# A change to a kernel

A Trainium2 kernel in raw Bass. Each change is traced through the code before it is run; then its result is given, and at the end why.

## The inputs

From the reference program:

~~~python
kernel_name = 'mk_macaron_d1_jaxref_r8_4761d8'
_drawn_inputs = setup_inputs
def setup_inputs(seed: int=0):
    np.random.seed(seed)
    _w = jnp.asarray
    def _L0_attn_setup():
        import jax, jax.numpy as jnp
        import numpy as np
        B, S, D = (2, 256, 256)
        H = 16
        HD = D // H
        key = jax.random.key(seed)
        ks = jax.random.split(key, 6)
        s = 1.0 / np.sqrt(D)
        return {'inputs': jax.random.normal(ks[0], (B, S, D), dtype=jnp.float32), 'w_q': jax.random.normal(ks[1], (D, D), dtype=jnp.float32) * s, 'w_k': jax.random.normal(ks[2], (D, D), dtype=jnp.float32) * s, 'w_v': jax.random.normal(ks[3], (D, D), dtype=jnp.float32) * s, 'w_o': jax.random.normal(ks[4], (D, D), dtype=jnp.float32) * s, 'b_o': jax.random.normal(ks[5], (D,), dtype=jnp.float32) * 0.02}
    _L0_attn_in = _L0_attn_setup()
    def _L0_ffn_setup():
        import jax, jax.numpy as jnp
        import numpy as np
        NUM_EXPERTS = 8
        TOP_K = 2
        key = jax.random.key(seed)
        ks = jax.random.split(key, 5)
        B, L, D, H = (2, 256, 256, 512)
        return {'layer_input': jax.random.normal(ks[0], (B, L, D), jnp.float32), 'router_weight': jax.random.normal(ks[1], (NUM_EXPERTS, D), jnp.float32) * 0.02, 'w_in': jax.random.normal(ks[2], (NUM_EXPERTS, 2 * H, D), jnp.float32) * 0.02, 'w_out': jax.random.normal(ks[3], (NUM_EXPERTS, D, H), jnp.float32) * 0.02, 'bias': jax.random.normal(ks[4], (D,), jnp.float32) * 0.02}
    _L0_ffn_in = _L0_ffn_setup()
    _d = {'L0_attn_inputs': _L0_attn_in['inputs'], 'L0_attn_w_q': _L0_attn_in['w_q'], 'L0_attn_w_k': _L0_attn_in['w_k'], 'L0_attn_w_v': _L0_attn_in['w_v'], 'L0_attn_w_o': _L0_attn_in['w_o'], 'L0_attn_b_o': _L0_attn_in['b_o'], 'L0_ffn_router_weight': _L0_ffn_in['router_weight'], 'L0_ffn_w_in': _L0_ffn_in['w_in'], 'L0_ffn_w_out': _L0_ffn_in['w_out'], 'L0_ffn_bias': _L0_ffn_in['bias']}
    _x0 = _d['L0_attn_inputs']
    _d['L0_attn_inputs'] = jax.random.normal(jax.random.fold_in(jax.random.key(seed), 1), (4, 256, 256), dtype=_x0.dtype)
    del _x0
    return _d
def setup_inputs(seed=0):
    import zlib
    import numpy as np
    out = dict(_drawn_inputs(seed))
    spreads = {}
    factors = {'L0_attn_b_o': 2.732,
     'L0_ffn_router_weight': 3.912,
     'L0_ffn_w_in': 3.387,
     'L0_ffn_w_out': 3.394}
    for name, (base, spread) in spreads.items():
        noise = np.random.default_rng([zlib.crc32(name.encode()), seed]).standard_normal(out[name].shape)
        drawn = base * np.exp(spread * noise) if base else spread * noise
        out[name] = jnp.asarray(drawn.astype(out[name].dtype))
    for name, factor in factors.items():
        out[name] = (out[name] * factor).astype(out[name].dtype)
    return out
~~~

## The kernel

This version passes the check below. Parts that the changes do not touch are left out, as marked.

~~~python
from contextlib import ExitStack
import numpy as np
import concourse.bass as bass
from concourse import mybir
ALU = mybir.AluOpType
ACT = mybir.ActivationFunctionType
F32 = mybir.dt.float32
F16 = mybir.dt.float16
BF16 = mybir.dt.bfloat16
I32 = mybir.dt.int32
U32 = mybir.dt.uint32
F32R = mybir.dt.float32r
AX_X = mybir.AxisListType.X
P = 128
BATCH, SEQ, D = 4, 256, 256
T = BATCH * SEQ
TILES = T // P
DK = D // P
E, TOPK, H = 8, 2, 512
HK = H // P
HEADS, HD = 16, 16
HPC = P // HD
HPAIRS = HEADS // 2
CPAIRS = HPC // 2
SLAG = 2
BLOCKS = (TOPK * T + E * (P - 1)) // P
EVEN, ODD = (BLOCKS + 1) // 2, BLOCKS // 2
LAST = 2
# ... lines 29 to 31 left out
PE_ROWS = (((1, 1), (2, 1), (3, 1), (3, 0)), ((1, 1), (2, 1), (3, 1)))
DVE_ROWS = tuple(tuple((i, k) for i in range(T // P // 2) for k in range(TOPK) if (i, k) not in rows) for rows in PE_ROWS)
PAIRS = TOPK * TILES
NEG = -1.0e30
AHEAD = 4
FULL = TOPK * T // P
PEELED = 7
LOOPED = (BLOCKS - 2 - PEELED) // 2
AFTER = PEELED + 2 * LOOPED
EARLY = 3
# ... lines 42 to 47 stand in the diff
THIRDS = {2: (0, 2), 3: (2, 4), 4: (4, 6), 5: (6, 8)}
VSLOTS = 4
GROUPS = (range(0, TILES // 2), range(TILES // 2, TILES - 2), range(TILES - 2, TILES))
LBANK = (3, 7, 2)
# ... lines 52 to 62 left out
TPAIRS = TILES // 2
EPS = 1e-5
def build(nc, x_in, wq_in, wk_in, wv_in, wo_in, bo_in, wr_in, win_in, wout_in, bias_in, out):
    with ExitStack() as ctx:
        def sb(name, shape, dt=F32):
            return ctx.enter_context(nc.sbuf_tensor(name, shape, dt))
        def sem(name):
            return ctx.enter_context(nc.semaphore(name))
        bank = [ctx.enter_context(nc.psum_tensor(f"bank{i}", [P, 512], F32)) for i in range(8)]
        gate_dram = nc.dram_tensor("gate_scratch", (TOPK * T, 1), F32, kind="Internal").ap()
        xn_dram = nc.dram_tensor("xn_scratch", (T, D), F32, kind="Internal").ap()
        y_dram = nc.dram_tensor("y_scratch", (TOPK * T + BLOCKS * P, D), F32, kind="Internal").ap()
        w_hi = sb("w_hi", [P, E, DK, 2 * H], F32R)
        with ExitStack() as room:
            w_raw = room.enter_context(nc.sbuf_tensor("w_raw", [P, E, DK, 2 * H], F32))
        w_lo = sb("w_lo", [P, E, DK, 2 * H], F32R)
        with ExitStack() as room:
            slot_hot = [room.enter_context(nc.sbuf_tensor(f"slot_hot{k}", [P, TILES, P], F32R)) for k in range(LAST)]
        with ExitStack() as room:
            def room_sb(name, shape, dt=F32):
                return room.enter_context(nc.sbuf_tensor(name, shape, dt))
            v = room_sb("v", [P, TILES, HEADS, 3 * HD], BF16)
            v_rest = [room_sb(f"v_rest{u}", [P, HEADS, HD]) for u in range(VSLOTS)]
            with ExitStack() as inner_room:
                k_head = [inner_room.enter_context(nc.sbuf_tensor(f"k_head{u}", [P, 2, 2, SEQ], F32R)) for u in range(KSLOTS)]
            xnT_late = room_sb("xnT_late", [P, DK, T])
            wq, wk, wv, wo = [room_sb(name, [P, DK, D]) for name in ("wq", "wk", "wv", "wo")]
        w_out = sb("w_out", [P, E, HK, D])
        ctxT = wv
        xT_hi = [sb(f"xT_hi{u}", [P, DK, P], F32R) for u in range(2)]
        xT_lo = [sb(f"xT_lo{u}", [P, DK, P], F32R) for u in range(2)]
        q_hi, q_lo = xT_hi, xT_lo
        with ExitStack() as room:
            pT = [room_sb(f"pT{u}", [P, 2 * 3 * 2, P], F16) for u in range(2)]
            ctxv = room_sb("ctxv", [P, 2, HEADS, HD])
            room_sb("xnT_place", [P, DK, T])
            parts = [room_sb(f"parts{u}", [P, 2, 3 * 2, P], F16) for u in range(2)]
            k_hi = room_sb("k_hi", [P, DK, SEQ], F32R)
            k_lo = room_sb("k_lo", [P, DK, SEQ], F32R)
        with ExitStack() as room:
            room_sb("block_place", [P, 2 * 2 * D + 2 * H])
            gT_hi = room_sb("gT_hi", [P, HK, P], F32R)
            gT_lo = room_sb("gT_lo", [P, HK, P], F32R)
            wo_hi = [room_sb(f"wo_hi{u}", [P, HK, D], F32R) for u in range(2)]
            wo_lo = room_sb("wo_lo", [P, HK, D], F32R)
            gated_last = [room_sb(f"gated_last{part}", [P, D], F32R) for part in range(2)]
        with ExitStack() as room:
            gated_before = [room_sb("gated_before0", [P, D], F32R), room_sb("y_place", [P, D]),
                            room_sb("gated_before1", [P, D], F32R)]
        gated_rows = [gated_before[0::2], gated_last]
        arena = sb("arena", [P, 2 * 2 * D + 2 * H + 2 * HK * P + 3 * HK * D + 2 * D])
        def view(base, at, shape, dt=F32, names="abc"):
            words = int(np.prod(shape)) // (1 if dt in (F32, F32R) else 2)
            v = base[:, at:at + words]
            if dt != F32:
                v = v.bitcast(dt)
            if len(shape) > 1:
                dims = names[:len(shape)]
                v = v.rearrange(f"p ({' '.join(dims)}) -> p {' '.join(dims)}", **dict(zip(dims[1:], shape[1:])))
            return v, at + words
        w_out_words = w_out[:, :, :, :].rearrange("p e c d -> p (e c d)")
        xn, at = view(arena, 0, [TILES, D])
        xn_late = view(arena, at, [TILES, D])[0]
        xnT, at = view(arena, at, [DK, T])
        row_hot, at_hot = view(arena, at, [PAIRS, P], F16)
        blk_hot, at_hot = view(arena, at_hot, [PAIRS, BLOCKS + 1], F16)
        blk_pair, at_hot = view(arena, at_hot, [PAIRS, BLOCKS + 1], F16)
        xb, y = [None] * 2, [None] * 2
        at = 0
        for i in range(2):
            xb[i], at = view(arena, at, [D])
            y[i], at = view(arena, at, [D])
        sa, at = view(arena, at, [H])
# ... lines 136 to 142 stand in the diff
        ident = sb("ident", [P, P])
        ident_b = sb("ident_b", [P, P], BF16)
        neg_mask = sb("neg_mask", [P, P], BF16)
        before = sb("before", [P, P], F16)
        ones = sb("ones", [P, P], F16)
# ... lines 148 to 151 left out
        row_nos = sb("row_nos", [P, P], F16)
        blk_nos = sb("blk_nos", [P, BLOCKS + 1], F16)
        pair_id = sb("pair_id", [P, PAIRS, 2], F16)
# ... lines 155 to 157 left out
        x = sb("x", [P, TILES, D])
# ... lines 159 to 163 left out
        best_expert = sb("best_expert", [P, TILES, E], U32)
        choice = sb("choice", [P, TOPK, TILES, E])
        chosen = sb("chosen", [P, TILES, E], F16)
        gap = sb("gap", [P, TILES])
# ... lines 168 to 174 stand in the diff
        slot_token = sb("slot_token", [P, LAST, TILES])
        over_edge = sb("over_edge", [P, E, E])
        n_blocks = sb("n_blocks", [P, E])
        first_block = sb("first_block", [P, E])
        end_block = sb("end_block", [P, E])
        placed = sb("placed", [P, TOPK, TILES, E])
# ... lines 181 to 187 left out
        pair_i = sb("pair_i", [P, BLOCKS], I32)
        empty = sb("empty", [P, BLOCKS])
        scatter_row = sb("scatter_row", [P, BLOCKS], I32)
        gather_row = sb("gather_row", [P, BLOCKS], I32)
# ... lines 192 to 208 left out
        y_loaded = [sem(f"y_loaded{i}") for i in range(TPAIRS)]
# ... lines 210 to 230 left out
        plan_ready = sem("plan_ready")
# ... lines 232 to 260 left out
        v_rest_ready = sem("v_rest_ready")
        v_second_ready = sem("v_second_ready")
        v_ready = sem("v_ready")
# ... lines 264 to 271 left out
        tail_max_done = sem("tail_max_done")
        head_max_done = sem("head_max_done")
        head_probs_ready = sem("head_probs_ready")
# ... lines 275 to 281 stand in the diff
        ctx_ready = sem("ctx_ready")
        ctxT_done = sem("ctxT_done")
        ctxT_ready = sem("ctxT_ready")
# ... lines 285 to 287 left out
        block = ctx.enter_context(nc.Block())
        def logits_bank(t):
            return bank[LBANK[[t in tiles for tiles in GROUPS].index(True)]]
        def after_first(f, j, n):
            return f or not isinstance(j, int) or j >= n
        def y_bank(j):
            return 1 if isinstance(j, int) and j == BLOCKS - 1 else 6
        def reach(eng, signal, count):
            if not isinstance(count, int) or count > 0:
                eng.wait_ge(signal, count)
        def sweep(eng, step):
            step(0, False, True)
            with eng.Fori(1, BATCH) as b:
                step(b, True, True)
            step(BATCH, True, False)
        def steps_of(new):
            return range(HPAIRS if new else SUM_STEP)
        def divide(eng, b):
            eng.wait_ge(inv_ready, b)
            eng.wait_ge(ctx_summed, b * 2)
            for qt in range(2):
                ins = eng.tensor_tensor(ctxv[:, qt, :, :], ctxv[:, qt, :, :],
                                        bc(inv_sum[:, qt, :], 2, [P, HEADS, HD]), ALU.mult)
            ins.then_inc(ctx_ready, 1)
        def bc(ap, axis, shape):
            return ap.unsqueeze(axis).to_broadcast(shape)
# ... lines 314 to 321 stand in the diff
                rows = slice(2 * i, 2 * i + 2)
                sp.dma_start(x[:, rows, :], x_rows[:, rows, :]).then_inc(x_loaded[i], 16)
            sp.dma_start(wr[:, :, :], wr_in.rearrange("(k p) e -> p k e", p=P)).then_inc(router_loaded, 16)
            def load_w_out(e):
                sp.dma_start(w_out[:, e, :, :], wout_in[e].rearrange("(k p) n -> p k n", p=P)).then_inc(wout_loaded[e], 16)
            def pass_on_w_out():
                for e in range(E):
                    sp.wait_ge(wout_loaded[e], 32)
                    sp.sem_inc(wout_ready)
            def load_w_in(e):
                sp.dma_start(w_raw[:, e, :, :], win_in[e].rearrange("(k p) n -> p k n", p=P)).then_inc(win_loaded[e], 16)
# ... lines 333 to 337 left out
            for parity in range(2):
                sp.wait_ge(gathered[parity], 16)
            load_w_out(2)
            for e in range(EARLY + 1, E):
                load_w_in(e)
                load_w_out(e - 1)
                sp.wait_ge(win_loaded[e - 1], 16)
            load_w_out(E - 1)
# ... lines 346 to 355 stand in the diff
                if f:
                    for g in range(BATCH * HPAIRS):
                        turn_parts(g)
                    sp.wait_ge(logits_done, 2 * len(GROUPS))
                    for e in range(E):
                        if e == E // 2:
                            sp.wait_ge(gathered[0], 16 * (EVEN + 1))
                            sp.wait_ge(gathered[1], 16 * (ODD + 1))
                        load_w_out(e)
                    pass_on_w_out()
                sp.wait_ge(slots_ready, f + 1)
                sp.dma_start(gate_rows, gate[:, :, :]).then_inc(gates_stored, 16)
                sp.wait_ge(rows_zeroed, 16 * LAST * (f + 1))
                sp.wait_ge(scattered[0], 16 * S_EVEN * (f + 1))
# ... lines 370 to 376 stand in the diff
                        sp.dma_start(dst[:, :, :], src.rearrange("(k p) n -> p k n", p=P)).then_inc(attn_w_loaded, 16)
            for i in range(0, TILES, 2):
                sp.wait_ge(x_added, TILES + i + 2)
                sp.dma_start(out_rows[:, i:i + 2, :], x[:, i:i + 2, :]).then_inc(out_stored, 16)
            sp.wait_ge(out_stored, 16 * TPAIRS)
        @block.gpsimd
        def _(pool):
            steps = [0]
            def then(ins):
                steps[0] += 1
                ins.then_inc(const_step, 1)
                pool.wait_ge(const_step, steps[0])
            def iota(t, pattern, base, mult):
                then(pool.iota(t, pattern, base=base, channel_multiplier=mult, allow_small_or_imprecise_dtypes=True))
# ... lines 391 to 404 left out
            iota(block_edge[:, :], [[P, E]], 0, 0)
            then(pool.memset(block_edge[:, 0:1], -1.0))
            then(pool.memset(expert_before[:, :, :], 1.0))
            select(expert_before[:, :, :], [[1, E], [-1, E]], 0, 0, ALU.is_gt, 0.0)
            inverse_root(0, 0)
            iota(block_no[:, :], [[1, BLOCKS]], 0, 0)
            inverse_root(0, 1)
            iota(col[:, :], [[1, P]], 0, 0)
            inverse_root(0, 2)
# ... lines 414 to 420 stand in the diff
            then(pool.memset(neg_mask[:, :], 0.0))
            select(neg_mask[:, :], [[-1, P]], 0, 1, ALU.is_ge, NEG)
            then(pool.tensor_copy(ident_b[:, :], ident[:, :]))
            then(pool.memset(head_mask[:, :], 1.0))
            select(head_mask[:, :], [[-HD, HPC]], 0, 1, ALU.is_ge, 0.0)
            select(head_mask[:, :], [[HD, HPC]], HD - 1, -1, ALU.is_ge, 0.0)
            assert steps[0] == CONSTS
            def add_bias(phase, b, first=0, pairs=TPAIRS):
                pool.wait_ge(xn_ready, TILES * phase + 2 * (first + pairs))
                rows = x[:, 2 * first:2 * (first + pairs), :]
                pool.tensor_tensor(rows, rows, bc(b[:, :], 1, [P, 2 * pairs, D]), ALU.add).then_inc(bias_added, pairs)
# ... lines 432 to 456 left out
            def mark_tokens(f, k, half):
                if half == 0:
                    pool.wait_ge(wo_lo_ready, f * BLOCKS + FULL - 1 + LAST)
                for t in range(half * TILES // 2, (half + 1) * TILES // 2):
                    ins = pool.tensor_scalar(slot_hot[k][:, t, :], col[:, :], slot_token[:, k, t:t + 1], None, ALU.is_equal)
                ins.then_inc(slot_hot_ready, 1)
            def ffn(f):
                pool.wait_ge(plan_ready, f + 1)
                pool.wait_ge(xn_stored, 16 * (f + 1))
                if f:
                    for i in range(TPAIRS):
                        pool.wait_ge(y_loaded[i], 16)
# ... lines 469 to 473 left out
                for j in range(SCATTERED):
# ... lines 475 to 479 left out
                    elif j == SCATTERED // 2 + 2:
                        pool.wait_ge(gates_gathered, 16 * LAST * (f + 1))
                        pool.tensor_tensor(slot_gate[:, :], slot_gate[:, :], live[:, :], ALU.mult).then_inc(slot_gate_ready, 1)
# ... lines 483 to 491 left out
            def mask_keys(b, s):
# ... lines 493 to 497 left out
                for part, (k, ready) in enumerate(((k_hi, k_hi_ready), (k_lo, k_lo_ready))):
                    pool.wait_ge(ready, chunks)
                    for hh in range(2):
                        h = 2 * p + hh
                        ins = pool.tensor_tensor(k_head[s % KSLOTS][:, part, hh, :], k[:, c, :].bitcast(F32),
                                                 head_mask[:, h % HPC:h % HPC + 1].to_broadcast([P, SEQ]), ALU.mult)
                ins.then_inc(k_head_ready, 1)
# ... lines 505 to 517 left out
        def _(act):
            def turn_out(phase, pairs=range(TPAIRS)):
                to = xnT_late if phase == 2 else xnT
                for pair in pairs:
                    act.wait_ge(xnT_in_psum, 4 * phase + pair + 1)
                    act.activation(to[:, :, pair * 256:(pair + 1) * 256],
                                   bank[pair % 2][:, :].rearrange("p (k t) -> p k t", k=DK), ACT.Copy)\
                        .then_inc(xnT_ready, 1)
            def scale_rows(f):
# ... lines 527 to 533 stand in the diff
                act.activation(w_hi[:, e, half, :], w_raw[:, e, half, :], ACT.Copy).then_inc(w_hi_ready, 1)
            def copy_xT(f, j, u):
                act.wait_ge(xT_in_psum, f * BLOCKS + j + 1)
                if after_first(f, j, 2):
                    act.wait_ge(b_done, f * BLOCKS + j - 1)
                act.activation(xT_hi[u][:, :, :], bank[5][:, 0:D].rearrange("p (k t) -> p k t", k=DK), ACT.Copy)\
# ... lines 540 to 561 left out
            def copy_y(f, j, u, scatters_before):
# ... lines 563 to 565 left out
                if isinstance(j, int) and j == 1:
                    act.wait_ge(rows_zeroed, 16 * LAST * (f + 1))
                act.activation(y[u][:, :], bank[6][:, 0:D], ACT.Copy).then_inc(y_copied, 1)
# ... lines 569 to 574 left out
            def ffn(f):
                if f == 0:
                    turn_out(0, range(TPAIRS - 1))
                if f:
                    for n, t in enumerate(GROUPS[2]):
                        act.wait_ge(xnT_in_psum, 4 * 2 + TPAIRS + n)
                        act.activation(xnT_late[:, :, t * P:(t + 1) * P],
                                       bank[1 - n][:, 0:D].rearrange("p (k t) -> p k t", k=DK), ACT.Copy).then_inc(xnT_ready, 1)
# ... lines 583 to 592 left out
                act.activation(e1[:, :], gap[:, :], ACT.Exp).then_inc(e1_ready, 1)
# ... lines 594 to 602 left out
                act.wait_ge(plan_ready, f + 1)
# ... lines 604 to 633 left out
            def chunk(b, c):
                act.wait_ge(qk_done, b * DK + (c + 1))
                reach(act, head_scored, b * HPAIRS + (CPAIRS * (c + 1) - HPAIRS))
                act.activation(k_hi[:, c, :], bank[7][:, SEQ:2 * SEQ], ACT.Copy).then_inc(k_hi_ready, 1)
                act.activation(q_hi[c][:, :, :], bank[7][:, 0:SEQ].rearrange("p (q t) -> p q t", q=2), ACT.Copy,
                               scale=1.0 / SEQ ** 0.5).then_inc(qk_hi_ready, 1)
            def exps(b, s, tail):
# ... lines 641 to 652 left out
                for hh in range(2):
                    h = 2 * p + hh
                    keys = bank[2 + u][:, P * hh:P * (hh + 1)]
                    act.activation(keys, keys, ACT.Exp, bias=neg_max[u][:, 0, hh:hh + 1],
# ... lines 657 to 669 stand in the diff
                    if old and s == OUT_STEP:
                        act.wait_ge(ctxT_done, b)
                        act.activation(ctxT[:, :, :], bank[7][:, :].rearrange("p (k t) -> p k t", k=DK), ACT.Copy,
                                       scale=1.0 / P_SCALE).then_inc(ctxT_ready, 1)
                    if old if s < SLAG + 1 else new:
                        high(b, s)
                    if old if s < SLAG else new:
                        exps(b, s, True)
                    if not old and s == 0:
# ... lines 679 to 685 left out
                    if s in VALUES and not old:
                        first, last = VALUES[s]
                        for t in range(first, last + 1):
                            if t < last:
                                act.wait_ge(v_done, t + 1)
                                act.activation(v[:, t, :, 0:HD],
                                               bank[VBANK[t]][:, 0:D].rearrange("p (h d) -> p h d", h=HEADS),
                                               ACT.Copy).then_inc(v_first_ready, 1)
                            if s == 1 and t == first:
                                turn_out(1, (3,))
                            if t > first:
                                act.wait_ge(v_rest_ready, t)
                                act.activation(v[:, t - 1, :, HD:2 * HD], v_rest[(t - 1) % VSLOTS][:, :, :], ACT.Copy)\
                                    .then_inc(v_second_ready, 1)
            def finish():
                turn_out(2, (0, 1))
                for qt in range(2):
                    act.wait_ge(ctxT_done, BATCH + qt)
                    act.activation(ctxT[:, :, qt * P:(qt + 1) * P], bank[OBANK[qt]][:, 0:D].rearrange("p (k t) -> p k t", k=DK),
                                   ACT.Copy, scale=1.0 / P_SCALE).then_inc(ctxT_ready, 1)
# ... lines 706 to 711 left out
        def _(dve):
            steps = [0]
            def mark(ins):
                steps[0] += 1
                ins.then_inc(route_step, 1)
                return steps[0]
            def then(ins):
                dve.wait_ge(route_step, mark(ins))
            def measure(phase, i):
                two = slice(2 * i, 2 * i + 2)
# ... lines 722 to 727 left out
                dve.tensor_scalar(var_eps[:, two], mv[:, two, 1], EPS, None, ALU.add).then_inc(var_ready, 1)
            def scale(phase, i):
# ... lines 730 to 740 left out
            def split_low(e):
                for half in range(DK):
                    dve.wait_ge(w_hi_ready, DK * e + half + 1)
                    dve.tensor_tensor(w_lo[:, e, half, :], w_raw[:, e, half, :], w_hi[:, e, half, :].bitcast(F32),
                                      ALU.subtract).then_inc(w_lo_ready, 1)
            def best_of(f, n):
                dve.wait_ge(logits_done, len(GROUPS) * f + n + 1)
                for i in GROUPS[n]:
                    ins = dve.max(best[:, i, :], logits_bank(i)[:, i * E:(i + 1) * E])
                return mark(ins)
            def choose(n, best_at):
                tiles = GROUPS[n]
                dve.wait_ge(route_step, best_at)
                for i in tiles:
                    ins = dve.max_index(best_expert[:, i, :], best[:, i, :], logits_bank(i)[:, i * E:(i + 1) * E])
# ... lines 756 to 761 left out
            def route(f):
# ... lines 763 to 766 left out
                dve.tensor_tensor(gap[:, :], best[:, :, 1], best[:, :, 0], ALU.subtract).then_inc(gap_ready, 1)
# ... lines 768 to 812 left out
                then(one_hot(blk_hot, slice(0, PAIRS), block_twice, blk_nos))
                dve.tensor_tensor(blk_pair[:, :, :].rearrange("p q (n b) -> p q n b", b=2),
                                  blk_hot[:, :, :].rearrange("p q (n b) -> p q n b", b=2),
                                  bc(pair_id[:, :, :], 2, [P, PAIRS, (BLOCKS + 1) // 2, 2]), ALU.mult).then_inc(hot_ready, 1)
# ... lines 817 to 819 left out
                dve.wait_ge(route_step, past_at)
                then(dve.tensor_reduce(block_expert_f[:, :], past[:, :, :], AX_X, ALU.add))
                dve.tensor_scalar(block_expert[:, :], block_expert_f[:, :], float(E - 1), None, ALU.min)
# ... lines 823 to 829 stand in the diff
            def weigh_slots(f):
# ... lines 831 to 838 stand in the diff
                                         bc(tile_edge[:, :], 1, each), ALU.mult, ALU.subtract).then_inc(slots_ready, 1)
            def copy_xT_low(f, j, u):
                dve.wait_ge(xT_hi_ready, f * BLOCKS + j + 1)
                if after_first(f, j, 2):
                    dve.wait_ge(b_done, f * BLOCKS + j - 1)
                dve.tensor_tensor(xT_lo[u][:, :, :], bank[5][:, 0:D].rearrange("p (k t) -> p k t", k=DK),
                                  xT_hi[u][:, :, :].bitcast(F32), ALU.subtract).then_inc(xT_lo_ready, 1)
            def expert(j):
                return dve.value_load(block_expert[0:1, bass.ds(j, 1)], min_val=0, max_val=E - 1)
            def split_out_low(f, j, u, e):
# ... lines 849 to 851 left out
                dve.tensor_tensor(wo_lo[:, :, :], w_out[:, bass.ds(e, 1), :, :].rearrange("p o c d -> p (o c) d"),
                                  wo_hi[u][:, :, :].bitcast(F32), ALU.subtract).then_inc(wo_lo_ready, 1)
            def copy_gT_low(f, j):
                dve.wait_ge(gT_hi_ready, f * BLOCKS + j + 1)
                dve.tensor_tensor(gT_lo[:, :, :], bank[4][:, :].rearrange("p (c t) -> p c t", c=HK),
                                  gT_hi[:, :, :].bitcast(F32), ALU.subtract).then_inc(gT_lo_ready, 1)
            def gated(f, j, u):
# ... lines 859 to 862 left out
                dve.tensor_tensor(g[:, :], sa[:, :], bank[2 + u][:, :], ALU.mult).then_inc(g_done, 1)
            def add_half_bias(f, i):
                dve.wait_ge(bias_loaded, 32)
                dve.wait_ge(xn_ready, TILES * 2 * f + 2 * i + 2)
                two = x[:, 2 * i:2 * i + 2, :]
                dve.scalar_tensor_tensor(two, bc(bias_row[:, :], 1, [P, 2, D]), 0.5, two, ALU.mult, ALU.add)\
                    .then_inc(bias_added, 1)
            def gate_y_low(f, j):
                k = j - SCATTERED
                dve.wait_ge(gated_hi_ready, f * LAST + k + 1)
                dve.scalar_tensor_tensor(gated_rows[k][1][:, :], bank[y_bank(j)][:, 0:D], slot_gate[:, k:k + 1],
                                         gated_rows[k][0][:, :].bitcast(F32), ALU.mult, ALU.subtract).then_inc(gated_lo_ready, 1)
            def add_rows(f, i, k):
                dve.wait_ge(y_loaded[i], 16 * (f + 1))
                n = DVE_ROWS[f].index((i, k))
# ... lines 878 to 884 stand in the diff
                before = [n + 1 for n, (pair, k) in enumerate(DVE_ROWS[f]) if pair == i]
                if before:
                    dve.wait_ge(rows_added, f * len(DVE_ROWS[0]) + max(before))
                dve.wait_ge(spread_done, TPAIRS * f + i + 1)
                two = x[:, 2 * i:2 * i + 2, :].rearrange("p i d -> p (i d)")
                dve.tensor_tensor(two, two, bank[ACC_BANK[i]][:, :], ALU.add).then_inc(x_added, 2)
            def settle_all(f):
                settle(f, 0)
                for i in range(TPAIRS):
# ... lines 894 to 902 left out
                    if f == 0:
                        two = slice(2 * i, 2 * i + 2)
# ... lines 905 to 910 left out
                        dve.tensor_scalar(var_eps[:, two], mv[:, two, 1], EPS, None, ALU.add).then_inc(var_ready, 1)
# ... lines 912 to 958 left out
            def chunk(b, c):
# ... lines 960 to 962 left out
                dve.scalar_tensor_tensor(q_lo[c][:, :, :], bank[7][:, 0:SEQ].rearrange("p (q t) -> p q t", q=2),
                                         1.0 / SEQ ** 0.5, q_hi[c][:, :, :].bitcast(F32),
                                         ALU.mult, ALU.subtract).then_inc(qk_ready, 1)
            def maxima(b, s, tail):
                g = b * HPAIRS + (s - SLAG)
                u = s % 2
                if tail:
                    dve.wait_ge(tail_scored, g + 1)
                    reach(dve, tail_probs_ready, g * 2 - 2)
                    dve.tensor_reduce(neg_max[u][:, 1, :], bank[u][:, :].rearrange("p (h k) -> p h k", h=2),
                                      AX_X, ALU.max, negate=True).then_inc(tail_max_done, 1)
                else:
                    dve.wait_ge(head_scored, g + 1)
                    dve.tensor_reduce(neg_max[u][:, 0, :], bank[2 + u][:, 0:2 * P].rearrange("p (h k) -> p h k", h=2),
# ... lines 977 to 988 stand in the diff
                for qt in range(2):
                    dve.tensor_reduce(ctxv[:, qt, :, :], bank[5 + qt][:, :].rearrange("p (h w d) -> p h d w", w=2, d=HD),
                                      AX_X, ALU.add).then_inc(ctx_summed, 1)
# ... lines 992 to 997 left out
            def measure_batch(b):
                dve.wait_ge(attn_added, b + 2)
                for t in (2 * b, 2 * b + 1):
                    ins = dve.bn_stats(stats[:, t, :], x[:, t, :])
                ins.then_inc(stats_done, 1)
            def sum_up(first, pairs):
                dve.wait_ge(stats_done, first + pairs)
                tiles = slice(2 * first, 2 * (first + pairs))
                for t in range(2 * first, 2 * (first + pairs)):
                    ins = dve.bn_aggr(mv[:, t, :], stats[:, t, :])
                then(ins)
                dve.tensor_scalar(var_eps[:, tiles], mv[:, tiles, 1], EPS, None, ALU.add).then_inc(var_ready, pairs)
            def step(b, old, new):
                for s in steps_of(new):
# ... lines 1012 to 1032 left out
                    if s in VALUES and not old:
                        for t in range(*VALUES[s]):
                            dve.wait_ge(v_first_ready, t + 1)
                            reach(dve, v_ready, t + 1 - VSLOTS)
                            dve.tensor_tensor(v_rest[t % VSLOTS][:, :, :],
                                              bank[VBANK[t]][:, 0:D].rearrange("p (h d) -> p h d", h=HEADS),
                                              v[:, t, :, 0:HD], ALU.subtract).then_inc(v_rest_ready, 1)
                    if s in THIRDS and not old:
                        for t in range(*THIRDS[s]):
                            dve.wait_ge(v_second_ready, t + 1)
                            dve.tensor_tensor(v[:, t, :, 2 * HD:3 * HD], v_rest[t % VSLOTS][:, :, :], v[:, t, :, HD:2 * HD],
                                              ALU.subtract).then_inc(v_ready, 1)
# ... lines 1045 to 1050 left out
            def finish():
                dve.wait_ge(pv_done, BATCH * HEADS)
                for qt in range(2):
                    dve.tensor_reduce(ctxv[:, qt, :, :], bank[5 + qt][:, :].rearrange("p (h w d) -> p h d w", w=2, d=HD),
                                      AX_X, ALU.add).then_inc(ctx_summed, 1)
                    if qt == 0:
                        dve.reciprocal(inv_sum[:, :, :], row_sum[:, BATCH - 1, :, :]).then_inc(inv_ready, 1)
                        dve.wait_ge(inv_ready, BATCH)
                    dve.wait_ge(ctx_summed, 2 * (BATCH - 1) + qt + 1)
# ... lines 1060 to 1062 left out
                for qt, t in enumerate(GROUPS[2]):
                    dve.wait_ge(o_done, BATCH + qt)
                    dve.tensor_tensor(x[:, t, :], x[:, t, :], bank[OBANK[qt]][:, 0:D], ALU.add).then_inc(attn_added, 1)
                    dve.wait_ge(attn_added, BATCH + 1 + qt)
                    ins = dve.bn_stats(stats[:, t, :], x[:, t, :])
                ins.then_inc(stats_done, 1)
# ... lines 1069 to 1076 left out
        def _(pe):
# ... lines 1078 to 1080 left out
            def turn(phase, pairs=range(TPAIRS)):
                source = xn_late if phase == 2 else xn
                for pair in pairs:
# ... lines 1084 to 1086 left out
                    for k in range(DK):
                        for i in range(2):
                            at = k * 256 + i * P
# ... lines 1090 to 1092 left out
            def score_experts(f, pairs):
                source = xnT_late if f else xnT
# ... lines 1095 to 1168 left out
            def spread(f, j):
                k = j - SCATTERED
                pe.wait_ge(slot_hot_ready, 2 * (f * LAST + k + 1))
                pe.wait_ge(gated_lo_ready, f * LAST + k + 1)
                last_of = [k == LAST - 1 and all(pair != i for pair, _ in PE_ROWS[f]) for i in range(TPAIRS)]
                for i in range(TPAIRS):
                    for t in (2 * i, 2 * i + 1):
                        for part, rows in enumerate(gated_rows[k]):
                            last = pe.matmul(acc(t), slot_hot[k][:, t, :], rows[:, :], start=(k == 0 and part == 0 and t % 2 == 0),
                                             stop=(last_of[i] and part == 1 and t % 2 == 1), skip_group_check=True)
                    if last_of[i]:
                        last.then_inc(spread_done, 1)
            def acc(t):
                return bank[ACC_BANK[t // 2]][:, t % 2 * D:(t % 2 + 1) * D]
            def add_scaled(f):
                for n, (i, k) in enumerate(PE_ROWS[f]):
# ... lines 1185 to 1191 stand in the diff
            def ffn(f):
                if f == 0:
                    for pair in range(TPAIRS):
                        turn(0, (pair,))
# ... lines 1196 to 1218 left out
                pe.wait_ge(plan_ready, f + 1)
# ... lines 1220 to 1277 left out
            def scores(b, s, tail):
                g = b * HPAIRS + (s - SLAG)
                c, u = (s - SLAG) % HPAIRS // CPAIRS, s % 2
                keys = k_head[s % KSLOTS]
                mask = bc(neg_mask[:, :], 1, [P, 2, P])
                if tail:
                    if (s - SLAG) % CPAIRS == 0:
                        pe.wait_ge(qk_ready, b * DK + (c + 1 - (DK if s < SLAG else 0)))
                    pe.wait_ge(k_head_ready, g + 1)
                    reach(pe, low_ready, g * 2 - 3)
                    to = bank[u][:, :].rearrange("p (h k) -> p h k", h=2)
                else:
                    reach(pe, low_ready, g * 2 - 2)
                    to = bank[2 + u][:, 0:2 * P].rearrange("p (h k) -> p h k", h=2)
                width = SEQ if tail else P
                for n, (q, part) in enumerate(((q_hi[c], 0), (q_hi[c], 1), (q_lo[c], 0))):
                    pe.matmul(to, q[:, 1 if tail else 0, :], keys[:, part, :, 0:width], start=(n == 0), stop=False)
                pe.matmul(to[:, :, width - P:width], ident_b[:, :], mask, start=False, stop=True)\
                    .then_inc(tail_scored if tail else head_scored, 1)
# ... lines 1297 to 1304 stand in the diff
                    for i, (qt, kt) in ((4 + hh, (0, 0)), (2 * hh, (1, 0)), (2 * hh + 1, (1, 1))):
                        rows = v[:, bass.ds(b * 2 + (kt - 2 * ago), 1), h, :]
                        to = bank[5 + qt]
                        pe.matmul(to[:, both], turned[:, i, :], rows[:, :, 0:2 * HD], start=(kt == 0), stop=False)
                        pe.matmul(to[:, second], turned[:, i, :], rows[:, :, 2 * HD:3 * HD], start=False, stop=False)
                        last = pe.matmul(to[:, both], turned[:, 6 + i, :], rows[:, :, 0:2 * HD], start=False, stop=(kt == qt))
                    last.then_inc(pv_done, 1)
            def turn_context(b, new):
                pe.wait_ge(ctx_ready, b)
                if new:
# ... lines 1315 to 1327 left out
            def step(b, old, new):
                for s in steps_of(new):
                    if old and s == OUT_STEP + 1:
                        project_out(b)
                    if old if s < SLAG else new:
                        scores(b, s, True)
                    if not new and s >= SLAG:
                        pe.wait_ge(attn_added, BATCH)
                        warm(WARM_END, 7)
                    if not new and s == SUM_STEP - 1:
                        turn(2, (0,))
                    if old and s == OUT_STEP:
                        turn_context(b, new)
                    if new and s in CHUNK_STEP:
                        chunk(b, CHUNK_STEP.index(s))
                    if not old and s == SLAG + 1:
                        pe.wait_ge(v_rest_ready, 1)
                    if old if s < SLAG else new:
                        scores(b, s, False)
                    if old if s < SLAG + 3 else new:
                        if s == SLAG + 3:
                            if old:
                                pe.wait_ge(ctx_summed, b * 2)
                            else:
                                pe.wait_ge(v_rest_ready, TILES)
                                pe.wait_ge(v_ready, 2)
                        weigh(b, s)
                    if not old and s == 0:
                        turn(1, (1, 2))
                        pe.wait_ge(xnT_ready, TPAIRS + 2)
                    if not old and s == 1:
                        values(0, 1)
                        turn(1, (3,))
                        values(1, 2)
                        pe.wait_ge(xnT_ready, 2 * TPAIRS)
                    elif s in VALUES and not old:
                        values(*VALUES[s])
                if not old:
                    pe.wait_ge(v_ready, TILES)
            def turn_half(qt):
                pe.wait_ge(ctx_ready, BATCH + qt)
# ... lines 1369 to 1372 left out
            def project_half(qt):
                pe.wait_ge(ctxT_ready, BATCH + qt)
# ... lines 1375 to 1378 left out
            def finish():
# ... lines 1380 to 1388 left out
                pe.wait_ge(attn_added, BATCH + 1)
# ... lines 1390 to 1394 left out
def kernel(**inputs):
    import concourse.bacc as bacc
    from concourse.bass_utils import run_bass_kernel_spmd
    def lay(name, turned=False):
# ... lines 1399 to 1413 left out
    ins = [nc.dram_tensor(f"in_{n}", a.shape, F32, kind="ExternalInput").ap() for n, a in arrays.items()]
# ... lines 1415 to 1417 left out
~~~

## The check

Each version is built for the chip and then run in the instruction-level simulator with its race detector on. The run must end, and the outputs must be finite and agree with the reference within bounds. A version can fail by a data race, a semaphore race, a deadlock, NaN or inf, wrong values, a read of memory that it has not written, or a refusal by the build. The simulator fills memory that was never written with NaN and refuses most reads of bytes that still belong to an earlier tile.

## Change 1, to the kernel above

~~~diff
--- before.py
+++ after.py
@@ -42,6 +42,7 @@
 CONSTS = 24
 IDENT_CONSTS = 3
 KSLOTS = 2
+TURNS = 4
 P_SCALE = 2.0 ** 15
 VBANK = (3, 4, 5, 6, 5, 6, 5, 6)
 VALUES = {1: (0, 2), 2: (2, 4), 3: (4, 6), 4: (6, 8)}
@@ -136,7 +137,13 @@
         g, at = view(arena, at, [H])
         y_experts = TOPK * TILES // HK
         assert LAST + y_experts <= SCATTERED - FULL + 1 and LAST * TILES * P <= (SCATTERED - LAST * 2 - FULL + 1) * HK * D
-        y_in = view(w_out_words, LAST * HK * D, [TOPK, TILES, D])[0]
+        y_in = view(w_out_words, LAST * HK * D, [TILES, TOPK, D])[0]
+        at = E * HK * D - (TURNS - 2) * 2 * 2 * 3 * P
+        for u in range(2, TURNS):
+            more, at = view(w_out_words, at, [2 * 3 * 2, P], F16)
+            pT.append(more)
+            more, at = view(w_out_words, at, [2, 3 * 2, P], F16)
+            parts.append(more)
         wr = sb("wr", [P, DK, E])
         bias_row = sb("bias_row", [P, D])
         bo = sb("bo", [P, D])
@@ -168,7 +175,7 @@
         e1 = sb("e1", [P, TILES])
         den = sb("den", [P, TILES])
         unread = sb("unread", [P, TILES])
-        gate = sb("gate", [P, TOPK, TILES])
+        gate = sb("gate", [P, TILES, TOPK])
         tile_edge = sb("tile_edge", [P, TILES])
         live = sb("live", [P, LAST])
         slot_gate = sb("slot_gate", [P, LAST])
@@ -275,7 +282,7 @@
         tail_probs_ready = sem("tail_probs_ready")
         high_ready = sem("high_ready")
         low_ready = sem("low_ready")
-        pT_ready = [sem(f"pT_ready{u}") for u in range(2)]
+        pT_ready = [sem(f"pT_ready{u}") for u in range(TURNS)]
         pv_done = sem("pv_done")
         inv_ready = sem("inv_ready")
         ctx_summed = sem("ctx_summed")
@@ -314,8 +321,8 @@
         x_rows = x_in.rearrange("b (j p) d -> p (b j) d", p=P)
         out_rows = out.rearrange("b (j p) d -> p (b j) d", p=P)
         xn_rows = xn_dram.rearrange("(p i) d -> p i d", p=P)
-        gate_rows = gate_dram.rearrange("(k p i) o -> p k (i o)", p=P, k=TOPK)
-        y_rows = y_dram[0:TOPK * T, :].rearrange("(k p i) d -> p k i d", p=P, k=TOPK)
+        gate_rows = gate_dram.rearrange("(p i k) o -> p i (k o)", p=P, k=TOPK)
+        y_rows = y_dram[0:TOPK * T, :].rearrange("(p i k) d -> p i k d", p=P, k=TOPK)
         @block.sync
         def _(sp):
             for i in range(TPAIRS):
@@ -346,10 +353,10 @@
             for dst, src in ((bias_row, bias_in), (bo, bo_in)):
                 sp.dma_start(dst[:, :], src.partition_broadcast(P)).then_inc(bias_loaded, 16)
             def turn_parts(g):
-                u = g % 2
+                u = g % TURNS
                 sp.wait_ge(low_ready, g * 2 + 2)
-                if g > 1:
-                    sp.wait_ge(pv_done, g * 2 - 2)
+                if g >= TURNS:
+                    sp.wait_ge(pv_done, (g - TURNS) * 2 + 2)
                 sp.dma_start(pT[u][:, :, :], parts[u][:, :, :, :].rearrange("p a t k -> p (a t k)"), transpose=True)\
                     .then_inc(pT_ready[u], 16)
             for f in range(2):
@@ -370,7 +377,7 @@
                 sp.wait_ge(scattered[1], 16 * S_ODD * (f + 1))
                 for i in range(TPAIRS):
                     two = slice(2 * i, 2 * i + 2)
-                    sp.dma_start(y_in[:, :, two, :], y_rows[:, :, two, :]).then_inc(y_loaded[i], 16)
+                    sp.dma_start(y_in[:, two, :, :], y_rows[:, two, :, :]).then_inc(y_loaded[i], 16)
                 if f == 0:
                     sp.wait_ge(wo_lo_ready, BLOCKS)
                     for dst, src in ((wq, wq_in), (wk, wk_in), (wv, wv_in), (wo, wo_in)):
@@ -414,7 +421,7 @@
             iota(tile_edge[:, :], [[1, TILES]], 0, 0)
             then(pool.tensor_scalar(tile_edge[:, :], tile_edge[:, :], 1.0 / TILES, None, ALU.mult))
             inverse_root(0, 3)
-            iota(pair_id[:, :, :].rearrange("p (k i) b -> p k i b", k=TOPK), [[T, TOPK], [1, TILES], [0, 2]], 1, TILES)
+            iota(pair_id[:, :, :].rearrange("p (k i) b -> p k i b", k=TOPK), [[1, TOPK], [TOPK, TILES], [0, 2]], 1, TOPK * TILES)
             iota(row_nos[:, :], [[1, P]], 0, 0)
             iota(blk_nos[:, :], [[1, BLOCKS + 1]], 0, 0)
             iota(trash_id[:, :], [[P, BLOCKS]], TOPK * T + 1, 1)
@@ -527,7 +534,7 @@
                 for i, k in PE_ROWS[f]:
                     act.wait_ge(y_loaded[i], 16 * (f + 1))
                     for t in (2 * i, 2 * i + 1):
-                        ins = act.activation(y_in[:, k, t, :], y_in[:, k, t, :], ACT.Copy, scale=gate[:, k, t:t + 1])
+                        ins = act.activation(y_in[:, t, k, :], y_in[:, t, k, :], ACT.Copy, scale=gate[:, t, k:k + 1])
                     ins.then_inc(y_scaled, 1)
             def split_high(e, half):
                 act.wait_ge(win_loaded[e], 16)
@@ -657,13 +664,13 @@
                                    accum_out=row_sum[:, bass.ds(batch, 1), 0, h:h + 1]).then_inc(head_probs_ready, 1)
             def high(b, s):
                 g = b * HPAIRS + (s - SLAG - 1)
-                u = (s - 1) % 2
-                reach(act, pT_ready[u], b * (16 * HPAIRS // 2) + (s - SLAG - 1) // 2 * 16)
+                u, turn = (s - SLAG - 1) % 2, (s - SLAG - 1) % TURNS
+                reach(act, pT_ready[turn], b * (16 * HPAIRS // TURNS) + (s - SLAG - 1) // TURNS * 16)
                 act.wait_ge(tail_probs_ready, g * 2 + 2)
-                act.activation(parts[u][:, 0, 0:4, :], bank[u][:, :].rearrange("p (t k) -> p t k", t=4), ACT.Copy,
+                act.activation(parts[turn][:, 0, 0:4, :], bank[u][:, :].rearrange("p (t k) -> p t k", t=4), ACT.Copy,
                                scale=P_SCALE).then_inc(high_ready, 1)
                 act.wait_ge(head_probs_ready, g * 2 + 2)
-                act.activation(parts[u][:, 0, 4:6, :], bank[2 + u][:, 0:2 * P].rearrange("p (t k) -> p t k", t=2), ACT.Copy,
+                act.activation(parts[turn][:, 0, 4:6, :], bank[2 + u][:, 0:2 * P].rearrange("p (t k) -> p t k", t=2), ACT.Copy,
                                scale=P_SCALE).then_inc(high_ready, 1)
             def step(b, old, new):
                 for s in steps_of(new):
@@ -823,7 +830,8 @@
                 dve.wait_ge(pairs_done, f + 1)
                 pair_of = bank[7][:, 0:BLOCKS]
                 then(dve.tensor_scalar(pair_i[:, :], pair_of, 1.0, 1.0, ALU.max, ALU.subtract))
-                dve.tensor_scalar(gather_row[:, :], pair_i[:, :], T - 1, None, ALU.bitwise_and).then_inc(plan_ready, 1)
+                dve.tensor_scalar(gather_row[:, :], pair_i[:, :], TOPK.bit_length() - 1, None, ALU.logical_shift_right)\
+                    .then_inc(plan_ready, 1)
                 then(dve.scalar_tensor_tensor(empty[:, :], pair_of, 0.0, trash_id[:, :], ALU.is_equal, ALU.mult))
                 dve.scalar_tensor_tensor(scatter_row[:, :], pair_of, 1.0, empty[:, :], ALU.subtract, ALU.add)\
                     .then_inc(scatter_ready, 1)
@@ -831,8 +839,8 @@
                 dve.wait_ge(e1_ready, f + 1)
                 then(dve.tensor_scalar(den[:, :], e1[:, :], 1.0, None, ALU.add))
                 then(dve.reciprocal(den[:, :], den[:, :]))
-                then(dve.tensor_scalar(gate[:, 0, :], den[:, :], 0.5, None, ALU.mult))
-                then(dve.tensor_tensor(gate[:, 1, :], gate[:, 0, :], e1[:, :], ALU.mult))
+                then(dve.tensor_scalar(gate[:, :, 0], den[:, :], 0.5, None, ALU.mult))
+                then(dve.tensor_tensor(gate[:, :, 1], gate[:, :, 0], e1[:, :], ALU.mult))
                 dve.tensor_scalar(live[:, :], bank[7][:, SCATTERED:BLOCKS], 0.0, None, ALU.is_gt)
                 each = [P, LAST, TILES]
                 dve.scalar_tensor_tensor(slot_token[:, :, :], bc(gather_row[:, SCATTERED:BLOCKS], 2, each), 1.0 / TILES,
@@ -878,7 +886,7 @@
                 if n:
                     dve.wait_ge(rows_added, f * len(DVE_ROWS[0]) + n)
                 for t in (2 * i, 2 * i + 1):
-                    ins = dve.scalar_tensor_tensor(x[:, t, :], y_in[:, k, t, :], gate[:, k, t:t + 1], x[:, t, :],
+                    ins = dve.scalar_tensor_tensor(x[:, t, :], y_in[:, t, k, :], gate[:, t, k:k + 1], x[:, t, :],
                                                    ALU.mult, ALU.add)
                 ins.then_inc(rows_added, 1)
             def settle(f, i):
@@ -977,12 +985,12 @@
                                       AX_X, ALU.max, negate=True).then_inc(head_max_done, 1)
             def low(b, s, tail):
                 g = b * HPAIRS + (s - SLAG - 1)
-                u = (s - 1) % 2
+                u, turn = (s - SLAG - 1) % 2, (s - SLAG - 1) % TURNS
                 tiles = slice(0, 4) if tail else slice(4, 6)
                 source = bank[u][:, :] if tail else bank[2 + u][:, 0:2 * P]
                 dve.wait_ge(high_ready, g * 2 + (1 if tail else 2))
-                dve.scalar_tensor_tensor(parts[u][:, 1, tiles, :], source.rearrange("p (t k) -> p t k", k=P), P_SCALE,
-                                         parts[u][:, 0, tiles, :], ALU.mult, ALU.subtract).then_inc(low_ready, 1)
+                dve.scalar_tensor_tensor(parts[turn][:, 1, tiles, :], source.rearrange("p (t k) -> p t k", k=P), P_SCALE,
+                                         parts[turn][:, 0, tiles, :], ALU.mult, ALU.subtract).then_inc(low_ready, 1)
             def add_up(b):
                 sums = row_sum[:, bass.ds(b - 1, 1), :, :].rearrange("p o q h -> p (o q) h")
                 dve.wait_ge(pv_done, b * HEADS)
@@ -1185,7 +1193,7 @@
                     pe.wait_ge(y_scaled, f * len(PE_ROWS[0]) + n + 1)
                     last_of = all(pair != i for pair, _ in PE_ROWS[f][n + 1:])
                     for t in (2 * i, 2 * i + 1):
-                        last = pe.matmul(acc(t), ident[:, :], y_in[:, k, t, :], start=False, stop=(last_of and t % 2 == 1),
+                        last = pe.matmul(acc(t), ident[:, :], y_in[:, t, k, :], start=False, stop=(last_of and t % 2 == 1),
                                          skip_group_check=True)
                     if last_of:
                         last.then_inc(spread_done, 1)
@@ -1297,8 +1305,9 @@
             def weigh(b, s):
                 g = b * HPAIRS + (s - SLAG - 3)
                 ago = s < SLAG + 3
-                turned = pT[(s - 1) % 2]
-                pe.wait_ge(pT_ready[(s - 1) % 2], b * (16 * HPAIRS // 2) + ((s - SLAG - 3) // 2 + 1) * 16)
+                turn = (s - SLAG - 3) % TURNS
+                turned = pT[turn]
+                pe.wait_ge(pT_ready[turn], b * (16 * HPAIRS // TURNS) + ((s - SLAG - 3) // TURNS + 1) * 16)
                 for hh in range(2):
                     h = 2 * ((s - SLAG - 3) % HPAIRS) + hh
                     both, second = slice(2 * HD * h, 2 * HD * (h + 1)), slice(2 * HD * h + HD, 2 * HD * (h + 1))
~~~

### Trace

1. Hunks in order.
 - `TURNS = 4` is added.
 - `y_in` becomes `[TILES, TOPK, D]`. Two more `pT` and two more `parts` are cut from the end of `w_out_words`.
 - `gate` becomes `[P, TILES, TOPK]`.
 - `pT_ready` becomes four semaphores.
 - `gate_rows` and `y_rows` use row order (p i k).
 - `turn_parts` uses slot `g % TURNS` and an earlier `pv_done` count.
 - The `y_in` load, the `pair_id` iota, `scale_rows`, `add_rows` and `add_scaled` are re-indexed.
 - `high`, `low` and `weigh` use `turn`.
 - `gather_row` becomes a right shift.
 - `weigh_slots` writes strided gate columns.

2. Space in `w_out_words`. The total is 8*4*256 = 8192 words. `y_in` starts at 2*4*256 = 2048 and takes 4096, ending at 6144. The new start is 8192 - 2*2*2*3*128 = 5120. Each F16 view has 1536 elements, or 768 words. So `pT[2]` is 5120..5888, `parts[2]` 5888..6656, `pT[3]` 6656..7424 and `parts[3]` 7424..8192. The end is exact. Every offset is a multiple of 3072 bytes from 20480, so relative to the tensor's start the 32-byte rule for a transpose destination is kept. Bitcast and rearrange are what `view` already does for `row_hot`.

3. Do those views collide with `y_in`? Words 5120..6144 are tiles 6 and 7, that is pair i=3. Its readers in ffn 0 are the rows (3,1) and (3,0) of `PE_ROWS[0]`: ACT scales them in place and PE multiplies them. `DVE_ROWS[0]` is (0,0), (0,1), (1,0), (2,0), so VectorE never reads pair 3 there. PE's last read raises `spread_done`, and `settle` waits `spread_done, TPAIRS * f + i + 1` before adding x. The first write to `parts[2]` is `high` for g=2, at s=5 of b=0. Earlier in ACT's program, at s=1, stands `turn_out(1, (3,))`, which waits `xnT_in_psum` at 8. That is the transpose of normalized pair 3, which comes from the settled x. The link from `x_added` through `scale` to `turn` is partly left out, but it is a data dependence on those rows. The write is therefore behind the PE reads.

4. Does `pT[2]` by DMA come too early? `turn_parts(2)` skips the `pv_done` wait since 2 < 4, but waits `low_ready` at 6. That count needs `low` for g=2, hence `high` for g=2, hence step 3's chain. The wait on `low_ready` settles it. `turn_parts(3)` waits 8 and follows the same chain.

5. Do experts 6 and 7 still have readers? The ffn-0 splits read them in ACT (`wo_hi`) and VectorE (`wo_lo`). SP waits `wo_lo_ready, BLOCKS` before loading the attention weights into `wq` and the others, and attention needs those weights. That covers the VectorE reads, each of which takes `wo_hi` as input and so follows the ACT read. Who waits on the first `load_w_out(6)` and `load_w_out(7)` is in lines left out; those loads must land before the splits use them.

6. The other end: the reload for ffn 1. SP runs `turn_parts` for all 32 g, then waits `logits_done, 2 * len(GROUPS)` = 6, then calls `load_w_out`. The sixth logits group needs tiles 6 and 7 after attention, behind PE's last `weigh`, which waited for the last transposes. Both `parts` and `pT` are finished with. The second `y_in` load comes later on the same SP program, after the scatters of ffn 1.

7. Slot numbers. With s=3, b=0: g=0, turn 0; s=7: g=4, turn 0. At b=1, s=0: g=5, and (0-3)%4 = 1 = 5%4. Middle, b=2, s=5: g=18, turn 2 = 18%4. Last, b=4, s=2: g=31, turn 3. Since 8 is divisible by 4, the Python constants hold for the register b too. The bank parity (s-3)%2 equals the former (s-1)%2.

8. Wait of `high`: 32b + ((s-3)//4)*16. For g=4 it is 16, one transpose out of `parts[0]`. For g=5 (b=1, s=0) it is 32-16 = 16: slot 1 had g=1 only. For g=18 it is 64, from g=2, 6, 10, 14. For g=31 it is 128-16 = 112, seven earlier uses. The counts are exact. `low` writes part 1 only after `high_ready` of the same g, so it inherits this.

9. Wait of `weigh`: 32b + ((s-5)//4+1)*16. g=0 (s=5): 16. g=3 (b=1, s=0): 32 + (-2+1)*16 = 16. g=31 (b=4, s=4): 128 + 0 = 128, the eighth transpose on slot 3. Right buffer, right count.

10. Reuse of `pT`: `turn_parts(4)` waits `pv_done` at 2, both heads of g=0; `turn_parts(31)` waits 56, g=0 to 27. Could two DMAs fill one semaphore at once? `weigh(g-4)` had waited for the full count of that slot before `pv_done`, so the previous increment is complete. Up to four transposes may now overlap, but all issue from SP. The Trainium skill's DMA page counts those as one stream; its corruption case needs two streams.

11. Does the slack remove an ordering used elsewhere? `high(g)` now follows transpose g-4, not g-2. PSUM banks are guarded by `low_ready` in `scores`, `neg_max` by `tail_probs_ready` for the tail, context sums by `pv_done` and `ctx_summed`, and `ctxT` by `ctxT_done`. None of these goes through `pT_ready`. Every changed wait is weaker, and each waits on earlier work, so no new cycle arises.

12. Pair numbering. The iota gives 1 + k + 2i + 16p; the maximum is 1+1+14+2032 = 2048, still exact in F16. Subtracting 1 gives row (p*8+i)*2+k, which both DRAM views use. `gather_row` = pair >> 1 = p*8+i, the row of `xn_rows`. `TOPK.bit_length() - 1` = 1, an integer immediate on int32 data, like the former `T - 1` under a bitwise op. The raw-bit mode of the skill's VectorE page keeps logical shifts exact. An empty slot gives 0 and row 0, as needed; scatter rows for empties go to -1 + `trash_id`, outside the pairs.

13. Consumers. `slot_token` uses the token number, whose meaning is unchanged. `gate[:, :, 0]` and `gate[:, :, 1]` are `[P, 8]`, matching `den` and `e1`. `gate[:, t, k:k+1]` is `[P, 1]`. The gate store is `[P,8,2]` to `[P,8,2]`; the y load is `[P,2,2,256]` both sides. The `q` order (k i) in `blk_hot` is untouched and matches the iota's rearranged order. The gate gather is left out; its table is indexed by the same pair number on both sides of the printed code.

14. Weighing. No count, slot or index is off. The riskiest access is the write of `parts[2]` over `y_in` tile 7; ACT's own `turn_out(1, (3,))` before it, fed by `settle`'s `spread_done` wait, closes that. The remaining doubt lies in the omitted first-load waits of `w_out` and in omitted users of pair numbers. The forecast is a pass.

Verdict before the run: it passes the check (chance of passing: 85 in 100).

### Result

The version failed with a data race.

~~~text
RaceCondition: Single-core race (core 0)
WRITE(w_out) without proper synchronization with prior op READ(k_head1) which is PE instruction #917, but this WRITE is only synchronized with PE instructions through #915.
Prior Instruction I-4911 :  PE Matmult out=[dt.float32@bank1_set:[[512, 128], [1, 512]]] in=[dt.float32r@k_head1_set+512:[[1024, 128], [1, 512]], dt.float32r@xT_hi0_set+128:[[256, 128], [1, 128]]] start_tensor_calc=False stop_tensor_calc=False tile_size=(128, 128) tile_position=(0, 0) 
Current Instruction I-1377 : ACT Activation wait:S[tail_probs_ready]>=6 out=[dt.float16@w_out_set+11776:[[16384, 128], [1, 512]]] in=[dt.float32@bank0_set:[[512, 128], [1, 512]], 0, 32768, 0] func=ActivationFunctionType.Copy  update:S[high_ready]++1
~~~

## Trying a fix

`high(2)` writes `parts[2]` at half-word 11776 of `w_out`, word 5888. The prior line is a `scores` matmul reading part 1 of `k_head1`. `w_out` is allocated where the closed room held `v` (words 0..3072), `v_rest` (..4096), `k_head0` and `k_head1` (..6144), then `wq`, `wk`, `wv`, `wo` (..8192). The line `at = E * HK * D - ...` puts the new slots at 5120..8192, on `k_head1`, all four attention weights and `ctxT`, which attention still uses. A wait cannot cure that; four turns need 3072 words that are idle throughout. Of the printed rooms only `v_rest` falls idle, with 1024 words, and the arena's 6656 are all used. So the extra slots must go and `TURNS` return to two; the generic turn arithmetic and the new row order stay.

~~~diff
--- before.py
+++ after.py
@@ -43,5 +43,5 @@
 IDENT_CONSTS = 3
 KSLOTS = 2
-TURNS = 4
+TURNS = 2
 P_SCALE = 2.0 ** 15
 VBANK = (3, 4, 5, 6, 5, 6, 5, 6)
@@ -139,10 +139,4 @@
         assert LAST + y_experts <= SCATTERED - FULL + 1 and LAST * TILES * P <= (SCATTERED - LAST * 2 - FULL + 1) * HK * D
         y_in = view(w_out_words, LAST * HK * D, [TILES, TOPK, D])[0]
-        at = E * HK * D - (TURNS - 2) * 2 * 2 * 3 * P
-        for u in range(2, TURNS):
-            more, at = view(w_out_words, at, [2 * 3 * 2, P], F16)
-            pT.append(more)
-            more, at = view(w_out_words, at, [2, 3 * 2, P], F16)
-            parts.append(more)
         wr = sb("wr", [P, DK, E])
         bias_row = sb("bias_row", [P, D])
~~~

No attention buffer then lies on a live one. With two turns the waits become the earlier counts: `high` 64b + ((s-3)//2)*16, `weigh` one transpose more for the same pair, and `pv_done` at 2g-2. The new risk is a fault hidden behind the race: pair 2 of `y_in` now covers all of `k_head0`, and a left-out user of pair numbers may expect the old order. Both routes look ordered in print, so a pass is likely. Chance of passing: 87 in 100.

The patched version passed the check.

The run confirms that removing the four views and returning to two turns cures the race; the check passed, though not on a chip. It gives up the deeper transpose buffering, half of the change; the row order stays. "four turns need 3072 words" is the need of the two extra turns. One extra slot, a `pT` and a `parts` of 768 words each, would not fit in the 1024 words of `v_rest` either.

## Why change 1 failed

The deciding rule is the code's allocation order: a tensor allocated after a room closes takes the room's bytes. Before the change only `y_in` was cut from `w_out`, and attention made no access through it; the reload waited for `logits_done`. The hazard is not only the simulator's: the Trainium skill's big-picture page calls unsynchronised concurrent access to the same memory a real hazard.

The trace in hindsight. Step 2 placed the new buffers correctly inside `w_out_words`, but step 3 then asked only "Do those views collide with `y_in`?". It assumed that `w_out`'s bytes had no other tenants during attention. No step visited the allocation block, where the room closes just before `w_out = sb("w_out", [P, E, HK, D])`. Adding up that room, 3072 + 1024 + 2048 + 4*512, gives exactly 8192 words, the size of `w_out`.

Step 5 came close: it noted that SP waits `wo_lo_ready, BLOCKS` before loading the attention weights, without asking why those loads depend on readers of `w_out`.

Step 4's "The wait on `low_ready` settles it" is false. That chain covers `y_in`, while `pT[2]` lies on `k_head1`, which PE and Pool still use for later pairs. Step 14's choice of riskiest access named the right buffer and the wrong neighbour. The slot and semaphore counts in steps 7 to 9 stand.

To carry over. When a change cuts new buffers out of an existing tensor in a kernel that closes allocation rooms, lay out by address every tensor sharing those bytes. Then check each one's live range against the whole live range of each new buffer, not only the views already taken from that tensor.
